# A change to a kernel

A Trainium2 kernel in Tile. Each change is traced through the code before it is run; then its result is given, and at the end why.

## The kernel

This version passes the check below. Parts that the changes do not touch are left out, as marked.

~~~python
from contextlib import ExitStack
import concourse.bass as bass
import concourse.tile as tile
from concourse import mybir
from concourse.masks import make_identity
from concourse._compat import with_exitstack
F32 = mybir.dt.float32
I32 = mybir.dt.int32
U8 = mybir.dt.uint8
AF = mybir.ActivationFunctionType
ALU = mybir.AluOpType
AX = mybir.AxisListType
PSUM = bass.MemoryType.PSUM
P = 128
BN_EPS = 0.001
LN_EPS = 1e-5
SLOPE = 0.2
NEG0 = -1e30
NEG = -9e15 / SLOPE
V_BIAS1, V_GAMMA1, V_BETA1, V_BIAS2, V_GAMMA2, V_BETA2, V_BW, V_A1, V_A2, V_L2, V_L3 = (
    0, 2, 4, 6, 7, 8, 9, 10, 11, 12, 16)
N_VECS = 20
BF16 = mybir.dt.bfloat16
F8 = mybir.dt.float8e4
U32 = mybir.dt.uint32
# ... lines 26 to 31 stand in the diff
    tc: tile.TileContext,
    x: bass.AP,
    adj: bass.AP,
    adjt: bass.AP,
    k1: bass.AP,
    k2: bass.AP,
    w1: bass.AP,
    vecs: bass.AP,
    b_w: bass.AP,
    b_a: bass.AP,
    out: bass.AP,
):
    nc = tc.nc
    B, N, D = x.shape
    assert D == P and N % 512 == 0
    C = N // P
    H = N // 512
    G = C // 4
    const = ctx.enter_context(tc.tile_pool(name="const", bufs=1))
    state = ctx.enter_context(tc.tile_pool(name="state", bufs=1))
    small = ctx.enter_context(tc.tile_pool(name="small", bufs=4))
    ps_big = ctx.enter_context(tc.tile_pool(name="ps_big", bufs=2, space=PSUM))
    ps_tr = ctx.enter_context(tc.tile_pool(name="ps_tr", bufs=2, space=PSUM))
    ps_acc = ctx.enter_context(tc.tile_pool(name="ps_acc", bufs=2, space=PSUM))
    ident = const.tile([P, P], F32, name="ident")
    make_identity(nc, ident)
    vec = const.tile([P, N_VECS], F32, name="vec")
    nc.sync.dma_start(vec, vecs)
# ... lines 60 to 65 left out
    bw_row = const.tile([P, D], F32, name="bw_row")
    nc.sync.dma_start(bw_row, b_w.to_broadcast([P, D]))
    ba_col = const.tile([P, 1], F32, name="ba_col")
    nc.sync.dma_start(ba_col, b_a.to_broadcast([P, 1]))
    a1_rep = const.tile([P, P], F32, name="a1_rep")
    nc.vector.tensor_copy(a1_rep, vec[:, V_A1:V_A1 + 1].to_broadcast([P, P]))
    neg_half = const.tile([P, C], F32, name="neg_half")
    nc.vector.memset(neg_half, -0.5)
    negm = const.tile([P, B * C], F32, name="negm")
    rsum = const.tile([P, B * C], F32, name="rsum")
    stats1 = const.tile([P, 2, B * H, 6], F32, name="stats1")
    stats2 = const.tile([P, B * H, 6], F32, name="stats2")
    hid = [state.tile([P, N], F32, name=f"hid{b}") for b in range(B)]
    def rsqrt(dst, var, eps, n):
        t = small.tile([P, C], F32, name="rs_t")
        nc.gpsimd.tensor_scalar(t[:, :n], var, eps, 1.0, ALU.add, ALU.mult)
        nc.gpsimd.tensor_tensor(dst, t[:, :n], neg_half[:, :n], ALU.pow)
    def transpose_to(dst, src):
        for g in range(G):
            pt = ps_tr.tile([P, 4, P], F32, name="pt")
            for k in range(4):
                c = 4 * g + k
                nc.tensor.transpose(pt[:, k, :], src[:, c * P:(c + 1) * P], ident)
            nc.scalar.copy(dst[:, 4 * g:4 * g + 4, :], pt)
    def batch_norm_affine(scale, shift, stats, bias, gamma, beta):
        mv = small.tile([P, 2], F32, name="bn_mv")
        nc.vector.bn_aggr(mv, stats)
        rstd = small.tile([P, 1], F32, name="bn_rstd")
        rsqrt(rstd, mv[:, 1:2], BN_EPS, 1)
        nc.vector.tensor_mul(scale, rstd, gamma)
        mean = small.tile([P, 1], F32, name="bn_mean")
        nc.vector.tensor_add(mean, mv[:, 0:1], bias)
        off = small.tile([P, 1], F32, name="bn_off")
        nc.vector.tensor_sub(off, bias, mean)
        nc.vector.scalar_tensor_tensor(shift, off, scale, beta, ALU.mult, ALU.add)
    with tc.tile_pool(name="l0", bufs=3) as l0, tc.tile_pool(name="wn", bufs=2) as wnp:
        def masked_logits(b, c, with_max):
            at = l0.tile([P, N], I32, name="at", bufs=4)
            nc.sync.dma_start(at, adjt[b, c * P:(c + 1) * P, :])
            pen = l0.tile([P, N], F32, name="pen", bufs=2)
            nc.vector.tensor_scalar(pen, at, 0.0, NEG0, ALU.is_equal, ALU.mult)
            lg = l0.tile([P, N], F32, name="lg")
            nc.vector.tensor_tensor(lg, at, pen, ALU.add)
            if with_max is not None:
                nc.vector.tensor_reduce(with_max, lg, AX.X, ALU.max)
            return lg
        for b in range(B):
            xn = l0.tile([P, C, D], F32, name="xn", bufs=2)
            nc.sync.dma_start(xn, x[b].rearrange("(c p) d -> p c d", p=P))
            for h in range(H):
                wn = wnp.tile([P, C, 512], F32, name="wn")
                for q in range(4):
                    c = 4 * h + q
                    col = b * C + c
                    mx = small.tile([P, 1], F32, name="mx")
                    lg = masked_logits(b, c, mx)
                    nc.vector.tensor_scalar(negm[:, col:col + 1], mx, -1.0, None, ALU.mult)
                    sm = small.tile([P, 1], F32, name="sm")
                    nc.scalar.activation(lg, lg, AF.Exp, bias=negm[:, col:col + 1], accum_out=sm)
                    rs = small.tile([P, 1], F32, name="rs")
                    nc.vector.reciprocal(rs, sm)
                    nc.vector.scalar_tensor_tensor(
                        rsum[:, col:col + 1], mx, 0.1 * NEG0, rs, ALU.is_gt, ALU.mult)
                    nc.vector.tensor_scalar(lg, lg, rsum[:, col:col + 1], None, ALU.mult)
                    transpose_to(wn[:, :, q * P:(q + 1) * P], lg)
                pz = ps_acc.tile([P, 512], F32, name="pacc")
                for i in range(C):
                    nc.tensor.matmul(pz, xn[:, i, :], wn[:, i, :], start=(i == 0), stop=(i == C - 1))
                cols = slice(h * 512, (h + 1) * 512)
                nc.vector.tensor_copy(hid[b][:, cols], pz)
                pr = ps_big.tile([P, 2, 512], F32, name="pbig")
                for s in range(2):
                    nc.tensor.matmul(pr[:, s, :], k1_sb[:, s * P:(s + 1) * P], hid[b][:, cols],
                                     start=True, stop=True)
                    nc.vector.bn_stats(stats1[:, s, b * H + h, :], pr[:, s, :])
        scale1 = const.tile([P, 2], F32, name="scale1")
        shift1 = const.tile([P, 2], F32, name="shift1")
        for s in range(2):
            batch_norm_affine(
                scale1[:, s:s + 1], shift1[:, s:s + 1], stats1[:, s].rearrange("p n k -> p (n k)"),
                vec[:, V_BIAS1 + s:V_BIAS1 + s + 1], vec[:, V_GAMMA1 + s:V_GAMMA1 + s + 1],
                vec[:, V_BETA1 + s:V_BETA1 + s + 1])
        for b in range(B):
            rbn = l0.tile([P, 2, N], F32, name="rbn", bufs=2)
            for h in range(H):
                cols = slice(h * 512, (h + 1) * 512)
                pr = ps_big.tile([P, 2, 512], F32, name="pbig")
                for s in range(2):
                    nc.tensor.matmul(pr[:, s, :], k1_sb[:, s * P:(s + 1) * P], hid[b][:, cols],
                                     start=True, stop=True)
                    nc.scalar.activation(rbn[:, s, cols], pr[:, s, :], AF.Identity,
                                         bias=shift1[:, s:s + 1], scale=scale1[:, s:s + 1])
            vn = l0.tile([P, C, D], F32, name="vn", bufs=2)
            for g in range(G):
                pv = ps_tr.tile([P, 4, P], F32, name="pt")
# ... lines 161 to 169 left out
            pp = [ps_acc.tile([P, 512], F32, name="pacc") for _ in range(H)]
# ... lines 171 to 176 left out
            for h in range(H):
                cols = slice(h * 512, (h + 1) * 512)
                nc.scalar.activation(hid[b][:, cols], pp[h], AF.Identity,
                                     bias=vec[:, V_BIAS2:V_BIAS2 + 1])
# ... lines 181 to 187 left out
    loads = ctx.enter_context(tc.tile_pool(name="loads", bufs=2))
    masks = ctx.enter_context(tc.tile_pool(name="masks", bufs=C))
    rows = ctx.enter_context(tc.tile_pool(name="rows", bufs=2))
    work = ctx.enter_context(tc.tile_pool(name="work", bufs=1))
    class Norm:
        def __init__(self):
            self.res = rows.tile([P, C, D], F32, name="res", bufs=1)
            self.mv = small.tile([P, C, 2], F32, name="ln_mv", bufs=2)
        def collect(self, c):
            st = small.tile([P, 6], F32, name="ln_st")
            nc.vector.bn_stats(st, self.res[:, c, :])
            nc.vector.bn_aggr(self.mv[:, c, :], st)
# ... lines 200 to 202 left out
            y = rows.tile([P, C, D], F32, name="xl")
# ... lines 204 to 208 left out
        norm = Norm()
        for g in range(G):
            pt = ps_tr.tile([P, 4, P], F32, name="pt")
# ... lines 212 to 218 left out
    def transposed(xl):
        xt = work.tile([P, N], F32, name="xt")
        transpose_to(xt.rearrange("p (c d) -> p c d", d=P), xl.rearrange("p c d -> p (c d)"))
        return xt
    def attention_layer(b, xin):
        xt = transposed(xin)
        ph = ps_big.tile([P, N], F32, name="pbig")
# ... lines 226 to 229 left out
        nc.scalar.activation(ht, ph, AF.Identity, bias=vec[:, V_BW:V_BW + 1])
        ps1 = ps_big.tile([P, N], F32, name="pbig")
# ... lines 232 to 234 left out
        s1 = work.tile([P, N], F32, name="s1")
        nc.scalar.copy(s1, ps1)
        ps2 = ps_tr.tile([P, 4, P], F32, name="pt")
# ... lines 238 to 242 left out
        hn = work.tile([P, C, D], F32, name="hn")
# ... lines 244 to 247 left out
        po = [ps_acc.tile([P, 512], F32, name="pacc") for _ in range(H)]
        for c in range(C):
            at = loads.tile([P, N], I32, name="adjt", bufs=3)
# ... lines 251 to 258 left out
            sm = small.tile([P, 1], F32, name="sm")
            nc.scalar.activation(e, e, AF.Exp, bias=nm, accum_out=sm)
            rs = small.tile([P, 1], F32, name="rs")
            nc.vector.reciprocal(rs, sm)
            hs = work.tile([P, D], F32, name="hs", bufs=2)
# ... lines 264 to 281 left out
    def relation_layer(xin, ms, v0):
        xt = transposed(xin)
        hw = []
        for k in range(4):
            t = work.tile([P, N], F32, name="hw", bufs=4)
            nc.scalar.mul(t, xt, vec[:, v0 + k:v0 + k + 1])
            hw.append(t)
        norm = Norm()
        def weights(c):
            e = work.tile([P, N], F32, name="e", bufs=3)
            nc.gpsimd.memset(e, NEG)
            for k in range(4):
                ps = ps_big.tile([P, N], F32, name="pbig")
                for h in range(H):
                    cols = slice(h * 512, (h + 1) * 512)
                    nc.tensor.matmul(ps[:, cols], hw[k][:, c * P:(c + 1) * P], xt[:, cols],
                                     start=True, stop=True)
                nc.vector.copy_predicated(e, ms[c][:, k, :], ps)
            nc.vector.scalar_tensor_tensor(e, e, SLOPE, e, ALU.mult, ALU.max)
            nm = small.tile([P, 1], F32, name="nm")
            nc.vector.tensor_reduce(nm, e, AX.X, ALU.max, negate=True)
            sm = small.tile([P, 1], F32, name="sm")
            nc.scalar.activation(e, e, AF.Exp, bias=nm, accum_out=sm)
            rs = small.tile([P, 1], F32, name="rs")
            nc.vector.reciprocal(rs, sm)
            return e, rs
        def combine(c, e, rs):
            et = work.tile([P, C, P], F32, name="et", bufs=2)
            transpose_to(et, e)
            po = ps_acc.tile([P, 512], F32, name="pacc")
            for m in range(C):
                nc.tensor.matmul(po[:, :D], et[:, m, :], xin[:, m, :], start=(m == 0),
                                 stop=(m == C - 1))
            nc.vector.scalar_tensor_tensor(norm.res[:, c, :], po[:, :D], rs, xin[:, c, :],
                                           ALU.mult, ALU.add)
            norm.collect(c)
        last = None
        for c in range(C):
            now = weights(c)
            if last is not None:
                combine(c - 1, *last)
            last = now
        combine(C - 1, *last)
        return norm.apply()
    for b in range(B):
        x0 = loads.tile([P, C, D], F32, name="x0")
        nc.sync.dma_start(x0, x[b].rearrange("(c p) d -> p c d", p=P))
        nc.scalar.activation(hid[b], hid[b], AF.Identity, bias=shift2, scale=scale2)
        xl = residual_of_transposed(hid[b], x0)
        xl = attention_layer(b, xl)
        ms = relation_masks(b)
        xl = relation_layer(xl, ms, V_L2)
        xl = relation_layer(xl, ms, V_L3)
        nc.gpsimd.dma_start(out[b].rearrange("(c p) d -> p c d", p=P), xl)
@with_exitstack
def fast_path(ctx, tc, x, adj, adjt, k1, k2, w1, vecs, b_w, b_a, out, bad):
    nc = tc.nc
    B, N, D = x.shape
    C = N // P
    H = N // 512
    G = C // 4
    const = ctx.enter_context(tc.tile_pool(name="fconst", bufs=1))
    small = ctx.enter_context(tc.tile_pool(name="fsmall", bufs=4))
    dram = ctx.enter_context(tc.tile_pool(name="fdram", bufs=1, space=bass.MemoryType.DRAM))
    ident = const.tile([P, P], F32, name="f_ident")
    make_identity(nc, ident)
    vec = const.tile([P, N_VECS], F32, name="f_vec")
    nc.sync.dma_start(vec, vecs)
# ... lines 350 to 353 left out
    w1a = const.tile([P, D + 1], F32, name="f_w1a")
    nc.sync.dma_start(w1a[:, :D], w1)
    bw_row = const.tile([P, D], F32, name="f_bw_row")
    nc.sync.dma_start(bw_row, b_w.to_broadcast([P, D]))
    ba_col = const.tile([P, 1], F32, name="f_ba_col")
    nc.sync.dma_start(ba_col, b_a.to_broadcast([P, 1]))
    neg_half = const.tile([P, C], F32, name="f_neg_half")
    nc.vector.memset(neg_half, -0.5)
    neg_shift = const.tile([P, 1], F32, name="f_neg_shift")
    nc.vector.memset(neg_shift, -SHIFT)
    sq_bias = const.tile([P, 1], F32, name="f_sq_bias")
    nc.vector.memset(sq_bias, -0.5)
    sums = const.tile([P, 3, B * C], F32, name="f_sums")
    squares = const.tile([P, B, C], F32, name="f_squares")
    people = dram.tile([B, P, N], F32, name="f_people")
    def rsqrt(dst, var, eps, n):
        t = small.tile([P, C], F32, name="f_rs_t")
        nc.gpsimd.tensor_scalar(t[:, :n], var, eps, 1.0, ALU.add, ALU.mult)
        nc.gpsimd.tensor_tensor(dst, t[:, :n], neg_half[:, :n], ALU.pow)
    srow = const.tile([P, B * C], F32, name="f_srow")
# ... lines 374 to 376 left out
    with tc.tile_pool(name="f_l0", bufs=2) as l0, tc.tile_pool(name="f_l0c", bufs=1) as l0c, \
            tc.tile_pool(name="f_l0p", bufs=6, space=PSUM) as l0p:
        K = D + 2
        xss, zss, zfs, yfs = [], [], [], []
        for i in range(2):
            xss.append(l0c.tile([P, C, 3, K], BF16, name=f"f_xs{i}"))
            nc.gpsimd.memset(xss[i][:, :, :, D:], 0.0)
            nc.gpsimd.memset(xss[i][:, :, 0, D:D + 1], 1.0)
            zss.append(l0c.tile([P, C, 3, K], BF16, name=f"f_zs{i}"))
            nc.gpsimd.memset(zss[i][:, :, :, D:], 0.0)
            zfs.append(l0c.tile([P, C, K], F32, name=f"f_zf{i}"))
            nc.gpsimd.memset(zfs[i][:, :, D:], 0.0)
            nc.gpsimd.memset(zfs[i][:, :, D:D + 1], 1.0)
            yfs.append(l0c.tile([P, C, K], F32, name=f"f_yf{i}"))
# ... lines 391 to 395 left out
        def gram(which, t):
            for c in range(C):
                nc.tensor.matmul(pg[:, which * K:(which + 1) * K], t[:, c, :D], t[:, c, :],
                                 start=False, stop=False)
        def split3(dst, src, n):
            rest = l0.tile([P, C, D + 1], F32, name="f_rest")
            nc.scalar.copy(dst[:, :, 0, :n], src)
            nc.vector.tensor_sub(rest[:, :, :n], src, dst[:, :, 0, :n])
            nc.scalar.copy(dst[:, :, 1, :n], rest[:, :, :n])
            nc.vector.tensor_sub(dst[:, :, 2, :n], rest[:, :, :n], dst[:, :, 1, :n])
        def load_adj(src, b, name):
            tiles = []
            for q in range(0, C, 2):
                t = l0.tile([P, 2, N], I32, name=name, bufs=6)
                nc.sync.dma_start(t, src[b, q * P:(q + 2) * P, :].rearrange("(c p) n -> p c n", p=P))
                tiles.append(t)
            return tiles
        def product(dst, tiles, moving):
            for c in range(C):
                pz = l0p.tile([P, 512], F32, name="f_pz")
                for j in range(C):
                    a8 = tiles[j // 2].bitcast(F8)
                    nc.tensor.matmul(
                        pz[:, :3 * K], a8[:, j % 2, c * 512:(c + 1) * 512:4],
                        moving[:, j].rearrange("p k d -> p (k d)"), start=(j == 0), stop=(j == C - 1))
                nc.vector.tensor_reduce(
                    dst[:, c, :D + 1], pz[:, :3 * K].rearrange("p (k d) -> p d k", k=3)[:, :D + 1, :],
                    AX.X, ALU.add)
# ... lines 424 to 427 left out
        def region(b):
            at = load_adj(adj, b, "f_at")
            xs, zs, zf = xss[b % 2], zss[b % 2], zfs[b % 2]
            if b + 1 < B:
                features(b + 1)
            zr = l0.tile([P, C, D + 1], F32, name="f_zr", bufs=1)
            for c in range(C):
                junk = l0.tile([P, N], BF16, name="f_junk", bufs=1)
                nc.scalar.activation(junk, at[c // 2][:, c % 2, :], AF.Square, bias=sq_bias,
                                     accum_out=squares[:, b, c:c + 1])
            product(zr, at, xs)
            cnt = small.tile([P, C], F32, name="f_cnt")
            nc.vector.tensor_scalar(cnt, zr[:, :, D], TINY, None, ALU.max)
            zw = l0.tile([P, C, D + 1], F32, name="f_zw", bufs=1)
            rs = zw[:, :, D]
            nc.vector.reciprocal(rs, cnt)
            rsb = zw[:, :, D:D + 1].to_broadcast([P, C, D])
            nc.vector.tensor_mul(zf[:, :, :D], zr[:, :, :D], rsb)
            nc.vector.tensor_mul(zw[:, :, :D], zf[:, :, :D], rsb)
            split3(zs, zw, D + 1)
            return zf, zs
        def spread(b, zf, zs):
            tiles = load_adj(adjt, b, "f_att")
            yf = yfs[b % 2]
            product(yf, tiles, zs)
            nc.gpsimd.tensor_copy(srow[:, b * C:(b + 1) * C], yf[:, :, D])
            nc.scalar.dma_start(people[b].rearrange("p (c d) -> p c d", d=D), yf[:, :, :D])
            gram(0, zf)
            return yf
        features(0)
        held, yf = None, None
        for b in range(B + 1):
            now = region(b) if b < B else None
            if yf is not None:
                gram(1, yf)
            yf = spread(b - 1, *held) if b else None
            held = now
# ... lines 465 to 473 stand in the diff
        nc.vector.tensor_mul(var, mean, mean)
        nc.vector.tensor_sub(var, square, var)
        rstd = small.tile([P, 1], F32, name="f_bn_rstd")
        rsqrt(rstd, var, BN_EPS, 1)
        nc.vector.tensor_mul(scale, rstd, gamma)
        off = small.tile([P, 1], F32, name="f_bn_off")
        nc.vector.tensor_mul(off, mean, scale)
        nc.vector.tensor_sub(shift, beta, off)
    def on_columns(name, *pairs):
        pt = ps_acc.tile([P, 512], F32, name="f_pacc")
        for i, (lhs, rhs) in enumerate(pairs):
            nc.tensor.matmul(pt[:, 0:1], lhs, rhs, start=(i == 0), stop=(i == len(pairs) - 1))
        dst = small.tile([P, 1], F32, name=name)
        nc.vector.tensor_copy(dst, pt[:, 0:1])
        return dst
    def on_rows(name, col):
        rep = small.tile([P, P], F32, name="f_rep")
        nc.vector.tensor_copy(rep, col.to_broadcast([P, P]))
        pt = ps_acc.tile([P, 512], F32, name="f_pacc")
        nc.tensor.matmul(pt[:, :P], rep, ident, start=True, stop=True)
        dst = const.tile([P, P], F32, name=name)
        nc.scalar.copy(dst, pt[:, :P])
        return dst
    nc.vector.tensor_scalar(grams, grams, total, None, ALU.mult)
    pt1 = ps_acc.tile([P, 512], F32, name="f_pacc")
    nc.tensor.matmul(pt1[:, :2 * D], grams[:, 0, :D], k1_sb, start=True, stop=True)
    kk = const.tile([P, 2 * D], F32, name="f_kk")
    nc.vector.tensor_tensor(kk, pt1[:, :2 * D], k1_sb, ALU.mult)
    k1t = const.tile([P, 2, P], F32, name="f_k1t")
    pk = ps_tr.tile([P, 4, P], F32, name="f_pt")
    for s in range(2):
        nc.tensor.transpose(pk[:, s, :], k1_sb[:, s * P:(s + 1) * P], ident)
    nc.scalar.copy(k1t, pk[:, 0:2, :])
# ... lines 507 to 509 left out
    for s in range(2):
        half = slice(s * P, (s + 1) * P)
        mean = on_columns("f_mean", (k1_sb[:, half], grams[:, 0, D:D + 1]))
        square = on_columns("f_square", (kk[:, half], ones[:, 0:1]))
        affine(scale1[:, s:s + 1], shift1[:, s:s + 1], mean, square,
               vec[:, V_GAMMA1 + s:V_GAMMA1 + s + 1], vec[:, V_BETA1 + s:V_BETA1 + s + 1])
        nc.vector.tensor_scalar(k2s[:, s, :], k2_sb[:, s, :], scale1[:, s:s + 1], None, ALU.mult)
    pm = ps_acc.tile([P, 512], F32, name="f_pacc")
    m = const.tile([P, D], F32, name="f_m")
    for s in range(2):
        nc.tensor.matmul(pm[:, :D], k1t[:, s, :], k2s[:, s, :], start=(s == 0), stop=(s == 1))
    nc.scalar.copy(m, pm[:, :D])
    row = on_columns("f_row", *((k2_sb[:, s, :], shift1[:, s:s + 1]) for s in range(2)))
    s2 = small.tile([P, B * C], F32, name="f_s2", bufs=1)
    ssum = small.tile([P, 2], F32, name="f_ssum")
    nc.vector.tensor_mul(s2, srow, srow)
    nc.vector.tensor_reduce(ssum[:, 0:1], srow, AX.X, ALU.add)
    nc.vector.tensor_reduce(ssum[:, 1:2], s2, AX.X, ALU.add)
    pss = ps_acc.tile([P, 512], F32, name="f_pacc")
    nc.tensor.matmul(pss[:, 0:2], ones, ssum, start=True, stop=True)
    sall = small.tile([P, 2], F32, name="f_sall")
    nc.vector.tensor_scalar(sall, pss[:, 0:2], total, None, ALU.mult)
    pt2 = ps_acc.tile([P, 512], F32, name="f_pacc")
    nc.tensor.matmul(pt2[:, :D], grams[:, 1, :D], m, start=True, stop=True)
    mm = const.tile([P, D], F32, name="f_mm")
    nc.vector.tensor_tensor(mm, pt2[:, :D], m, ALU.mult)
# ... lines 536 to 538 left out
    nc.vector.scalar_tensor_tensor(mean, row, sall[:, 0:1], mean, ALU.mult, ALU.add)
    nc.vector.tensor_scalar(cross, cross, 2.0, None, ALU.mult)
    nc.vector.scalar_tensor_tensor(cross, row, sall[:, 1:2], cross, ALU.mult, ALU.add)
    nc.vector.scalar_tensor_tensor(square, row, cross, square, ALU.mult, ALU.add)
    scale2 = const.tile([P, 1], F32, name="f_scale2")
    shift2 = const.tile([P, 1], F32, name="f_shift2")
    affine(scale2, shift2, mean, square, vec[:, V_GAMMA2:V_GAMMA2 + 1], vec[:, V_BETA2:V_BETA2 + 1])
    nc.vector.tensor_mul(row, row, scale2)
    scale2_rows = on_rows("f_scale2_rows", scale2)
    shift2_rows = on_rows("f_shift2_rows", shift2)
    row_rows = on_rows("f_row_rows", row)
    nc.vector.tensor_mul(m, m, scale2_rows)
    pw = ps_tr.tile([P, 4, P], F32, name="f_pt")
    nc.tensor.transpose(pw[:, 0, :], w1a[:, :D], ident)
    w1t = const.tile([P, P], F32, name="f_w1t")
    nc.scalar.copy(w1t, pw[:, 0, :])
    reps = const.tile([P, 2, P], F32, name="f_reps")
    nc.vector.tensor_copy(reps[:, 0, :], vec[:, V_A1:V_A1 + 1].to_broadcast([P, P]))
    nc.vector.tensor_copy(reps[:, 1, :], vec[:, V_BW:V_BW + 1].to_broadcast([P, P]))
    a12 = const.tile([P, 1], F32, name="f_a12")
    nc.vector.tensor_add(a12, vec[:, V_A1:V_A1 + 1], vec[:, V_A2:V_A2 + 1])
    pa = ps_acc.tile([P, 512], F32, name="f_pacc")
    nc.tensor.matmul(pa[:, 0:P], w1t, reps[:, 0, :], start=True, stop=True)
    wa1_rep = const.tile([P, P], F32, name="f_wa1_rep")
    nc.scalar.copy(wa1_rep, pa[:, 0:P])
    pb = ps_acc.tile([P, 512], F32, name="f_pacc")
    nc.tensor.matmul(pb[:, 0:1], w1t, vec[:, V_A2:V_A2 + 1], start=True, stop=True)
    nc.scalar.copy(w1a[:, D:D + 1], pb[:, 0:1])
    pd = ps_acc.tile([P, 512], F32, name="f_pacc")
    nc.tensor.matmul(pd[:, 0:1], reps[:, 1, :], a12, start=True, stop=True)
# ... lines 569 to 742 stand in the diff
    nc.vector.tensor_scalar(good[:, 0, :], flat, 1 / HIGH, None, ALU.is_ge)
    nc.vector.tensor_scalar(good[:, 1, :], flat, 1 / LOW, None, ALU.is_le)
    binary = const.tile([P, B * C], F32, name="f_binary")
    nc.vector.tensor_scalar(binary, squares.rearrange("p b c -> p (b c)"), 0.25 * N, None, ALU.is_equal)
    worst = const.tile([P, 2], F32, name="f_worst")
    nc.vector.tensor_reduce(worst[:, 0:1], good.rearrange("p k n -> p (k n)"), AX.X, ALU.min)
    nc.vector.tensor_reduce(worst[:, 1:2], binary, AX.X, ALU.min)
# ... lines 750 to 756 stand in the diff
    nc = tc.nc
    args = (x, adj, adjt, k1, k2, w1, vecs, b_w, b_a, out)
    with tc.tile_pool(name="flag", bufs=1) as flag:
        bad = flag.tile([1, 1], I32, name="bad")
        fast_path(tc, *args, bad)
        seen = nc.values_load(bad[0:1, 0:1], min_val=0, max_val=P)
        with tc.If(seen > 0):
            general_path(tc, *args)
def kernel(x, adj, L0_gnn_kernel_1, L0_gnn_bias_1, L0_gnn_gamma_1, L0_gnn_beta_1, L0_gnn_kernel_2,
           L0_gnn_bias_2, L0_gnn_gamma_2, L0_gnn_beta_2, L1_gnn_W, L1_gnn_b_W, L1_gnn_a1, L1_gnn_a2,
           L1_gnn_b_a, L2_gnn_a_0, L2_gnn_a_1, L2_gnn_a_2, L2_gnn_a_3, L3_gnn_a_0, L3_gnn_a_1,
           L3_gnn_a_2, L3_gnn_a_3):
    import numpy as np
    import concourse.bacc as bacc
    from concourse.bass_utils import run_bass_kernel_spmd
    vectors = [L0_gnn_bias_1, L0_gnn_gamma_1, L0_gnn_beta_1, L0_gnn_bias_2, L0_gnn_gamma_2,
               L0_gnn_beta_2, L1_gnn_b_W, L1_gnn_a1, L1_gnn_a2, L2_gnn_a_0, L2_gnn_a_1, L2_gnn_a_2,
               L2_gnn_a_3, L3_gnn_a_0, L3_gnn_a_1, L3_gnn_a_2, L3_gnn_a_3]
    vecs = np.concatenate([np.asarray(v).reshape(-1, P) for v in vectors]).T
    adj = np.asarray(adj)
    laid = {
        "x": np.asarray(x),
        "adj": adj,
        "adjt": adj.swapaxes(1, 2),
# ... lines 781 to 788 left out
    arrays, args = {}, []
    for name, a in laid.items():
        a = np.ascontiguousarray(a)
        arrays[f"in_{name}_dram"] = a
        args.append(nc.dram_tensor(f"in_{name}_dram", a.shape, mybir.dt.from_np(a.dtype),
                                   kind="ExternalInput").ap())
    args.append(nc.dram_tensor("out_0_dram", laid["x"].shape, F32, kind="ExternalOutput").ap())
    with tile.TileContext(nc) as tc:
        kernel_body(tc, *args)
    r = run_bass_kernel_spmd(nc, [arrays], core_ids=[0])
    return r.results[0]["out_0_dram"]
~~~

## The check

Each version is built for the chip and then run in the instruction-level simulator with its race detector on. The run must end, and the outputs must be finite and agree with the reference within bounds. A version can fail by a data race, a semaphore race, a deadlock, NaN or inf, wrong values, a read of memory that it has not written, or a refusal by the build. The simulator fills memory that was never written with NaN and refuses most reads of bytes that still belong to an earlier tile. Tile gives a tile its slot at its first write; tiles of one tag take their slots in the order in which the code first writes them, while other ready work may be reordered; a deadlock over slots is found when the kernel is built.

## Change 1, to the kernel above

~~~diff
--- before.py
+++ after.py
@@ -26,6 +26,90 @@
 TINY = 2.0 ** -9
 SHIFT = 40.0
 LOW, HIGH = 1e-26, 1e36
+ROWS = 5
+LANES = 2
+PE, ACT, DVE, POOL, SP = "PE", "ACT", "DVE", "POOL", "SP"
+class Plan:
+    HOP = 0.15
+    NEAR = 0.3
+    def __init__(self):
+        self.ops, self.classes, self.writer, self.readers = [], {}, {}, {}
+    def tiles(self, cls, tiles):
+        self.classes[cls] = tiles
+    def op(self, batch, engine, cost, fn, reads=(), writes=(), args=(), mods=(), take=None, late=0.0):
+        i = len(self.ops)
+        handle = ("handle", i) if take else None
+        reads = list(reads) + list(args)
+        writes = list(writes) + list(mods) + ([handle] if take else [])
+        deps = set()
+        for k in reads + writes:
+            if k in self.writer:
+                deps.add(self.writer[k])
+        for k in writes:
+            deps.update(self.readers.get(k, ()))
+        for k in reads:
+            self.readers.setdefault(k, []).append(i)
+        for k in writes:
+            self.writer[k] = i
+            self.readers[k] = []
+        deps.discard(i)
+        handles = ([handle] if take else []) + list(args) + list(mods)
+        self.ops.append((batch, engine, cost, fn, deps, take, handles, late))
+        return handle
+    def run(self):
+        n = len(self.ops)
+        users, last = [[] for _ in range(n)], {}
+        for i, op in enumerate(self.ops):
+            for d in op[4]:
+                users[d].append(i)
+            for h in op[6]:
+                last[h] = last.get(h, 0) + 1
+        waits = [len(op[4]) for op in self.ops]
+        ready = [0.0] * n
+        free = {cls: [(0.0, k) for k in range(len(t))] for cls, t in self.classes.items()}
+        where, clock, starts = {}, {}, [0.0] * n
+        pending = {}
+        for i in range(n):
+            if not waits[i]:
+                pending.setdefault(self.ops[i][1], []).append(i)
+        order = []
+        while len(order) < n:
+            best = None
+            for engine, group in pending.items():
+                for i in group:
+                    batch, _, _, _, _, take, _, _ = self.ops[i]
+                    at = max(clock.get(engine, 0.0), ready[i])
+                    if take:
+                        if not free[take]:
+                            continue
+                        at = max(at, min(free[take])[0])
+                    mark = (at // self.NEAR, batch, i)
+                    if best is None or mark < best[0]:
+                        best = (mark, at, i)
+            _, at, i = best
+            batch, engine, cost, _, _, take, handles, late = self.ops[i]
+            pending[engine].remove(i)
+            if take:
+                slot = min(free[take])
+                free[take].remove(slot)
+                where[handles[0]] = (take, slot[1])
+            end = at + cost + late
+            starts[i], clock[engine] = at, at + cost
+            order.append(i)
+            for h in handles:
+                last[h] -= 1
+                if not last[h]:
+                    cls, k = where[h]
+                    free[cls].append((end + self.HOP, k))
+            for u in users[i]:
+                waits[u] -= 1
+                hop = 0.0 if self.ops[u][1] == engine and not late else self.HOP
+                ready[u] = max(ready[u], end + hop)
+                if not waits[u]:
+                    pending.setdefault(self.ops[u][1], []).append(u)
+        for i in sorted(order, key=lambda i: starts[i]):
+            tiles = [self.classes[where[h][0]][where[h][1]] for h in self.ops[i][6]]
+            self.ops[i][3](*tiles)
 @with_exitstack
 def general_path(
     ctx: ExitStack,
@@ -465,9 +549,9 @@
         gram(1, yf)
         nc.tensor.matmul(pg[:, :2 * K], nothing[:, :P], nothing, start=False, stop=True)
         nc.scalar.copy(grams, pg[:, :2 * K].rearrange("p (k d) -> p k d", k=2))
-    ps_big = ctx.enter_context(tc.tile_pool(name="fps_big", bufs=2, space=PSUM))
-    ps_tr = ctx.enter_context(tc.tile_pool(name="fps_tr", bufs=2, space=PSUM))
-    ps_acc = ctx.enter_context(tc.tile_pool(name="fps_acc", bufs=2, space=PSUM))
+    between = ExitStack()
+    ps_tr = between.enter_context(tc.tile_pool(name="fps_tr", bufs=2, space=PSUM))
+    ps_acc = between.enter_context(tc.tile_pool(name="fps_acc", bufs=4, space=PSUM))
     total = 1.0 / (B * N)
     def affine(scale, shift, mean, square, gamma, beta):
         var = small.tile([P, 1], F32, name="f_bn_var")
@@ -569,174 +653,208 @@
     k0 = const.tile([P, 1], F32, name="f_k0")
     nc.vector.tensor_tensor(k0, pd[:, 0:1], ba_col, ALU.add)
     nc.vector.tensor_scalar(k0, k0, -0.8, None, ALU.mult)
-    loads = ctx.enter_context(tc.tile_pool(name="f_loads", bufs=1))
-    rows = ctx.enter_context(tc.tile_pool(name="f_rows", bufs=1))
-    work = ctx.enter_context(tc.tile_pool(name="f_work", bufs=2))
-    mats = ctx.enter_context(tc.tile_pool(name="f_mats", bufs=2 * C))
-    xls = [rows.tile([P, C, D + 1], F32, name=f"f_xl{i}") for i in range(4)]
-    for t in xls:
-        nc.gpsimd.memset(t[:, :, D:D + 1], 1.0)
-    def adj_rows(b, c):
-        at = loads.tile([P, N], I32, name="f_adjt", bufs=5)
-        nc.sync.dma_start(at, adjt[b, c * P:(c + 1) * P, :])
-        return at
-    class Layer:
-        def __init__(self, y):
-            self.y = y
-            self.res = work.tile([P, C, D], F32, name="f_res")
-            self.mv = small.tile([P, C, 2], F32, name="f_ln_mv")
-        def collect(self, c):
+    between.close()
+    ps_big = ctx.enter_context(tc.tile_pool(name="fps_big", bufs=1, space=PSUM))
+    ps_bank = ctx.enter_context(tc.tile_pool(name="fps_bank", bufs=1, space=PSUM))
+    lanes = ctx.enter_context(tc.tile_pool(name="f_lanes", bufs=1))
+    plan = Plan()
+    class Lane:
+        def __init__(self, i):
+            def tile(shape, name):
+                return lanes.tile(shape, F32, name=f"f_{name}_{i}")
+            self.rows = [tile([P, C, D + 1], f"rows{k}") for k in range(2)]
+            for t in self.rows:
+                nc.gpsimd.memset(t[:, :, D:D + 1], 1.0)
+            self.xt = tile([P, N], "xt")
+            self.hw = tile([P, N], "hw")
+            self.hn = tile([P, C, D], "hn")
+            self.e = [tile([P, N], f"e{k}") for k in range(2)]
+            self.mats = [tile([P, N], f"mat{c}") for c in range(C)]
+            self.mv = [tile([P, C, 2], f"mv{k}") for k in range(2)]
+            self.rstd = [tile([P, C], f"rstd{k}") for k in range(2)]
+            self.off = [tile([P, C], f"off{k}") for k in range(2)]
+            self.r = tile([P, C], "r")
+            self.sm = tile([P, C], "sm")
+    lane = [Lane(i) for i in range(LANES)]
+    plan.tiles("row", [lanes.tile([P, N], I32, name=f"f_adjt{i}") for i in range(ROWS)])
+    for cls, n in (("yn", 1), ("x0", 2), ("sr", 1)):
+        plan.tiles(cls, [lanes.tile([P, C, D], F32, name=f"f_{cls}{i}") for i in range(n)])
+    plan.tiles("big", [ps_big.tile([P, N], F32, name=f"f_pbig{i}") for i in range(2)])
+    plan.tiles("bank", [ps_bank.tile([P, 512], F32, name=f"f_pbank{i}") for i in range(4)])
+    def steps(b):
+        ln = lane[b % LANES]
+        def key(*name):
+            return (b % LANES, *name)
+        def keys(name, span):
+            return [key(name, i) for i in span]
+        def op(engine, cost, fn, reads=(), writes=(), **kw):
+            return plan.op(b, engine, cost, fn, reads, writes, **kw)
+        def fours(g):
+            return range(4 * g, 4 * g + 4)
+        def cols(g):
+            return slice(g * 512, (g + 1) * 512)
+        def adj_row(c, after):
+            return op(SP, 1.4, lambda t: nc.sync.dma_start(t, adjt[b, c * P:(c + 1) * P, :]),
+                      after, take="row", late=1.5)
+        def collect(t, v, c):
             st = small.tile([P, 6], F32, name="f_ln_st")
-            nc.vector.bn_stats(st, self.res[:, c, :])
-            nc.vector.bn_aggr(self.mv[:, c, :], st)
-        def norm(self, g):
+            nc.vector.bn_stats(st, t[:, c, :D])
+            nc.vector.bn_aggr(ln.mv[v][:, c, :], st)
+        def norm(v, g):
+            t, mv, rstd, off = ln.rows[v], ln.mv[v], ln.rstd[v], ln.off[v]
             four = slice(4 * g, 4 * g + 4)
-            rstd = small.tile([P, 4], F32, name="f_ln_rstd")
-            rsqrt(rstd, self.mv[:, four, 1], LN_EPS, 4)
-            off = small.tile([P, 4], F32, name="f_ln_off")
-            nc.vector.scalar_tensor_tensor(off, self.mv[:, four, 0], -1.0, rstd, ALU.mult, ALU.mult)
-            for k in range(4):
-                c = 4 * g + k
-                nc.scalar.activation(self.y[:, c, :D], self.res[:, c, :], AF.Identity,
-                                     bias=off[:, k:k + 1], scale=rstd[:, k:k + 1])
-    def transposed(xt, xl, g):
-        pt = ps_tr.tile([P, 4, P], F32, name="f_pt")
-        for k in range(4):
-            nc.tensor.transpose(pt[:, k, :], xl[:, 4 * g + k, :D], ident)
-        nc.scalar.copy(xt[:, g * 512:(g + 1) * 512], pt.rearrange("p k d -> p (k d)"))
-    def first_norm(b, y):
-        x0 = loads.tile([P, C, D], F32, name="f_x0")
-        nc.sync.dma_start(x0, x[b].rearrange("(c p) d -> p c d", p=P))
-        yn = loads.tile([P, C, D], F32, name="f_yn")
-        nc.sync.dma_start(yn, people[b].rearrange("p (c d) -> p c d", d=D))
-        base = loads.tile([P, C, D], F32, name="f_base")
-        nc.gpsimd.tensor_tensor(
-            base, srow[:, b * C:(b + 1) * C][:, :, None].to_broadcast([P, C, D]),
-            row_rows[:, None, :].to_broadcast([P, C, D]), ALU.mult)
-        nc.gpsimd.tensor_tensor(base, base, shift2_rows[:, None, :].to_broadcast([P, C, D]), ALU.add)
-        nc.gpsimd.tensor_tensor(base, base, x0, ALU.add)
-        yt = work.tile([P, N], F32, name="f_xt")
-        layer = Layer(y)
+            def scales():
+                neg = small.tile([P, 4], F32, name="f_ln_neg")
+                nc.gpsimd.tensor_scalar(neg, mv[:, four, 0], -1.0, 1.0, ALU.mult, ALU.mult)
+                rsqrt(rstd[:, four], mv[:, four, 1], LN_EPS, 4)
+                nc.gpsimd.tensor_tensor(off[:, four], neg, rstd[:, four], ALU.mult)
+            op(POOL, 1.9, scales, keys(f"mv{v}", fours(g)), [key(f"scale{v}", g)])
+            def scaled():
+                for c in fours(g):
+                    nc.scalar.activation(t[:, c, :D], t[:, c, :D], AF.Identity,
+                                         bias=off[:, c:c + 1], scale=rstd[:, c:c + 1])
+            op(ACT, 1.7, scaled, [key(f"scale{v}", g)], keys(f"rows{v}", fours(g)))
+        def turn(src, reads, g, **kw):
+            def fn(pt, *rest):
+                for k, c in enumerate(fours(g)):
+                    nc.tensor.transpose(pt[:, k * P:(k + 1) * P], src(c, *rest), ident)
+            return op(PE, 0.6, fn, reads, [key("xt", g)], take="bank", **kw)
+        def rows_turned(v, g):
+            return turn(lambda c: ln.rows[v][:, c, :D], keys(f"rows{v}", fours(g)), g)
+        def copied(pt, g, dst, name, scale=None):
+            def fn(t):
+                if scale is None:
+                    nc.scalar.copy(dst[:, cols(g)], t)
+                else:
+                    nc.scalar.mul(dst[:, cols(g)], t, scale)
+            op(ACT, 0.6, fn, [], [key(name, g)], args=[pt])
+        y = ln.rows[0]
+        yn = op(SP, 1.5, lambda t: nc.sync.dma_start(t, people[b].rearrange("p (c d) -> p c d", d=D)),
+                take="yn", late=2.0)
+        x0 = op(SP, 1.5, lambda t: nc.sync.dma_start(t, x[b].rearrange("(c p) d -> p c d", p=P)),
+                take="x0", late=2.0)
+        sr = op(POOL, 1.9, lambda t: nc.gpsimd.tensor_tensor(
+            t, srow[:, b * C:(b + 1) * C][:, :, None].to_broadcast([P, C, D]),
+            row_rows[:, None, :].to_broadcast([P, C, D]), ALU.mult), take="sr")
+        op(POOL, 2.4, lambda t: nc.gpsimd.tensor_tensor(
+            t, t, shift2_rows[:, None, :].to_broadcast([P, C, D]), ALU.add), mods=[x0])
+        op(POOL, 2.4, lambda t, u: nc.gpsimd.tensor_tensor(u, u, t, ALU.add), args=[sr], mods=[x0])
         for g in range(G):
-            four = slice(4 * g, 4 * g + 4)
-            transposed(yt, yn, g)
-            pt = ps_tr.tile([P, 4, P], F32, name="f_pt")
-            for k in range(4):
-                c = 4 * g + k
-                nc.tensor.matmul(pt[:, k, :], yt[:, c * P:(c + 1) * P], m, start=True, stop=True)
-            nc.vector.tensor_add(layer.res[:, four, :], pt, base[:, four, :])
-            for k in range(4):
-                layer.collect(4 * g + k)
-            layer.norm(g)
-            yield
-    def attention_layer(b, xl, y):
-        xt = work.tile([P, N], F32, name="f_xt")
-        ps1 = ps_big.tile([P, N], F32, name="f_pbig")
+            pt = turn(lambda c, t: t[:, c, :], [], g, args=[yn])
+            copied(pt, g, ln.xt, "xt")
+            def product(t, g=g):
+                for k, c in enumerate(fours(g)):
+                    nc.tensor.matmul(t[:, k * P:(k + 1) * P], ln.xt[:, c * P:(c + 1) * P], m,
+                                     start=True, stop=True)
+            pp = op(PE, 0.9, product, [key("xt", g)], take="bank")
+            def add(t, u, g=g, y=y):
+                four = slice(4 * g, 4 * g + 4)
+                nc.vector.tensor_add(y[:, four, :D], t.rearrange("p (k d) -> p k d", d=D), u[:, four, :])
+                for c in fours(g):
+                    collect(y, 0, c)
+            op(DVE, 2.6, add, [], keys("rows0", fours(g)) + keys("mv0", fours(g)), args=[pp, x0])
+            norm(0, g)
+        xl, y = ln.rows
+        u, u2, hn = ln.e[0], ln.e[1], ln.hn
+        hk = [key("hn", c // 4) for c in range(C)]
         for g in range(G):
-            transposed(xt, xl, g)
-            cols = slice(g * 512, (g + 1) * 512)
-            nc.tensor.matmul(ps1[:, cols], wa1_rep, xt[:, cols], start=True, stop=True)
-        u = work.tile([P, N], F32, name="f_u", bufs=1)
-        nc.scalar.activation(u, ps1, AF.Exp)
-        u2 = work.tile([P, N], F32, name="f_u2", bufs=1)
-        nc.scalar.activation(u2, ps1, AF.Exp, scale=SLOPE)
-        yield
-        hn = work.tile([P, C, D], F32, name="f_hn", bufs=1)
-        r = small.tile([P, C], F32, name="f_r", bufs=2)
+            copied(rows_turned(0, g), g, ln.xt, "xt")
+        def reps(t):
+            for g in range(G):
+                nc.tensor.matmul(t[:, cols(g)], wa1_rep, ln.xt[:, cols(g)], start=True, stop=True)
+        s1 = op(PE, 1.8, reps, keys("xt", range(G)), take="big")
+        op(ACT, 1.05, lambda t: nc.scalar.activation(u, t, AF.Exp), [], [key("e", 0)], args=[s1])
+        op(ACT, 1.05, lambda t: nc.scalar.activation(u2, t, AF.Exp, scale=SLOPE), [], [key("e", 1)],
+           args=[s1])
         for c0 in range(0, C, 3):
             n = min(3, C - c0)
-            ph = ps_tr.tile([P, 4, P], F32, name="f_pt")
-            phv = ph.rearrange("p k d -> p (k d)")[:, :3 * (D + 1)].rearrange("p (k d) -> p k d", k=3)
-            for k in range(n):
-                c = c0 + k
-                nc.tensor.matmul(phv[:, k, :], xt[:, c * P:(c + 1) * P], w1a, start=True, stop=True)
-            nc.vector.tensor_tensor(hn[:, c0:c0 + n, :], phv[:, :n, :D],
-                                    bw_row[:, None, :].to_broadcast([P, n, D]), ALU.add)
-            nc.scalar.activation(r[:, c0:c0 + n], phv[:, :n, D], AF.Exp, bias=k0, scale=-(1 - SLOPE))
-        yield
-        ee = []
-        sm = small.tile([P, C], F32, name="f_sm", bufs=2)
+            def view(t, n=n):
+                return t[:, :3 * (D + 1)].rearrange("p (k d) -> p k d", k=3)[:, :n, :]
+            def heads(t, c0=c0, n=n, view=view):
+                for k in range(n):
+                    nc.tensor.matmul(view(t)[:, k, :], ln.xt[:, (c0 + k) * P:(c0 + k + 1) * P], w1a,
+                                     start=True, stop=True)
+            ph = op(PE, 0.22 * n, heads, keys("xt", range(G)), take="bank")
+            op(ACT, 0.3, lambda t, c0=c0, n=n, view=view: nc.scalar.activation(
+                ln.r[:, c0:c0 + n], view(t)[:, :, D], AF.Exp, bias=k0, scale=-(1 - SLOPE)),
+                [], keys("r", range(c0, c0 + n)), args=[ph])
+            op(DVE, 0.2 * n, lambda t, c0=c0, n=n, view=view: nc.vector.tensor_tensor(
+                hn[:, c0:c0 + n, :], view(t)[:, :, :D],
+                bw_row[:, None, :].to_broadcast([P, n, D]), ALU.add),
+                [], sorted({hk[c0 + k] for k in range(n)}), args=[ph])
         rs = sums[:, 0, b * C:(b + 1) * C]
-        hs = work.tile([P, C, D], F32, name="f_hs", bufs=1)
         for c in range(C):
-            t = work.tile([P, N], F32, name="f_t")
-            nc.vector.scalar_tensor_tensor(t, u2, r[:, c:c + 1], u, ALU.mult, ALU.max)
-            e = mats.tile([P, N], F32, name="f_mat")
-            nc.vector.scalar_tensor_tensor(e, t, 1.0, adj_rows(b, c), ALU.mult, ALU.mult,
-                                           accum_out=sm[:, c:c + 1])
-            ee.append(e)
+            row = adj_row(c, [key("e", 0)] if c < 2 else [key("mat", c - 2)])
+            op(DVE, 1.3, lambda c=c: nc.vector.scalar_tensor_tensor(
+                ln.mats[c], u2, ln.r[:, c:c + 1], u, ALU.mult, ALU.max),
+                [key("e", 0), key("e", 1), key("r", c)], [key("mat", c)])
+            op(DVE, 1.35, lambda t, c=c: nc.vector.scalar_tensor_tensor(
+                ln.mats[c], ln.mats[c], 1.0, t, ALU.mult, ALU.mult, accum_out=ln.sm[:, c:c + 1]),
+                [], [key("mat", c), key("sm", c)], args=[row])
             if c % 4 == 3:
-                four = slice(c - 3, c + 1)
-                nc.vector.reciprocal(rs[:, four], sm[:, four])
-                nc.vector.tensor_mul(hs[:, four, :], hn[:, four, :],
-                                     rs[:, four, None].to_broadcast([P, 4, D]))
-            yield
-        layer = Layer(y)
+                def heads_over_sums(c=c):
+                    four = slice(c - 3, c + 1)
+                    nc.vector.reciprocal(rs[:, four], ln.sm[:, four])
+                    nc.vector.tensor_mul(hn[:, four, :], hn[:, four, :],
+                                         rs[:, four, None].to_broadcast([P, 4, D]))
+                op(DVE, 0.9, heads_over_sums, keys("sm", range(c - 3, c + 1)), [key("hn", c // 4)])
         for c in range(C):
-            po = ps_acc.tile([P, 512], F32, name="f_pacc")
-            for j in range(C):
-                nc.tensor.matmul(po[:, :D], ee[j][:, c * P:(c + 1) * P], hs[:, j, :],
-                                 start=(j == 0), stop=(j == C - 1))
-            nc.vector.scalar_tensor_tensor(layer.res[:, c, :], po[:, :D], 0.0, xl[:, c, :D],
-                                           ALU.max, ALU.add)
-            layer.collect(c)
+            def product(t, c=c):
+                for j in range(C):
+                    nc.tensor.matmul(t[:, :D], ln.mats[j][:, c * P:(c + 1) * P], hn[:, j, :],
+                                     start=(j == 0), stop=(j == C - 1))
+            po = op(PE, 1.75, product, keys("mat", range(C)) + keys("hn", range(G)), take="bank")
+            def add(t, c=c, xl=xl, y=y):
+                nc.vector.scalar_tensor_tensor(y[:, c, :D], t[:, :D], 0.0, xl[:, c, :D],
+                                               ALU.max, ALU.add)
+                collect(y, 1, c)
+            op(DVE, 0.75, add, [key("rows0", c)], [key("rows1", c), key("mv1", c)], args=[po])
             if c % 4 == 3:
-                layer.norm(c // 4)
-            yield
-    def relation_layer(b, which, xl, a, y):
-        xt = work.tile([P, N], F32, name="f_xt")
-        hw = work.tile([P, N], F32, name="f_hw")
-        for g in range(G):
-            transposed(xt, xl, g)
-            nc.scalar.mul(hw[:, g * 512:(g + 1) * 512], xt[:, g * 512:(g + 1) * 512], a)
-        yield
-        pm = []
-        for c in range(C):
-            ps = ps_big.tile([P, N], F32, name="f_pbig")
-            for h in range(H):
-                cols = slice(h * 512, (h + 1) * 512)
-                nc.tensor.matmul(ps[:, cols], hw[:, c * P:(c + 1) * P], xt[:, cols],
-                                 start=True, stop=True)
-            e1 = work.tile([P, N], F32, name="f_t")
-            nc.scalar.activation(e1, ps, AF.Exp, bias=neg_shift)
-            e2 = work.tile([P, N], F32, name="f_e2")
-            nc.scalar.activation(e2, ps, AF.Exp, bias=neg_shift, scale=SLOPE)
-            nc.vector.tensor_max(e1, e1, e2)
-            m_c = mats.tile([P, N], F32, name="f_mat")
-            nc.vector.tensor_mul(m_c, e1, adj_rows(b, c))
-            pm.append(m_c)
-            yield
-        layer = Layer(y)
-        rs = sums[:, which, b * C:(b + 1) * C]
-        for c in range(C):
-            po = ps_acc.tile([P, 512], F32, name="f_pacc")
-            for j in range(C):
-                nc.tensor.matmul(po[:, :D + 1], pm[j][:, c * P:(c + 1) * P], xl[:, j, :],
-                                 start=(j == 0), stop=(j == C - 1))
-            nc.vector.reciprocal(rs[:, c:c + 1], po[:, D:D + 1])
-            nc.vector.scalar_tensor_tensor(layer.res[:, c, :], po[:, :D], rs[:, c:c + 1],
-                                           xl[:, c, :D], ALU.mult, ALU.add)
-            layer.collect(c)
-            if c % 4 == 3:
-                layer.norm(c // 4)
-            yield
-    def batch(b):
-        ya, yb = xls[2 * (b % 2):2 * (b % 2) + 2]
-        yield from first_norm(b, ya)
-        yield from attention_layer(b, ya, yb)
-        yield from relation_layer(b, 1, yb, vec[:, V_L2:V_L2 + 1], ya)
-        yield from relation_layer(b, 2, ya, vec[:, V_L3:V_L3 + 1], yb)
-        nc.gpsimd.dma_start(out[b].rearrange("(c p) d -> p c d", p=P), yb[:, :, :D])
-    half = (2 + 2 + 2 * C + 2 * (1 + 2 * C)) // 2
-    active, started, steps = [], 0, 0
-    while active or started < B:
-        if started < B and steps % half == 0:
-            active.append(batch(started))
-            started += 1
-        for g in list(active):
-            if next(g, g) is g:
-                active.remove(g)
-        steps += 1
+                norm(1, c // 4)
+        for which, a in ((1, vec[:, V_L2:V_L2 + 1]), (2, vec[:, V_L3:V_L3 + 1])):
+            v = which % 2
+            xl, y = ln.rows[v], ln.rows[1 - v]
+            for g in range(G):
+                pt = rows_turned(v, g)
+                copied(pt, g, ln.xt, "xt")
+                copied(pt, g, ln.hw, "hw", a)
+            for c in range(C):
+                e, e2 = ln.mats[c], ln.e[c % 2]
+                row = adj_row(c, [key("xt", 0)] if c < 2 else [key("mat", c - 2)])
+                def scores(t, c=c):
+                    for g in range(G):
+                        nc.tensor.matmul(t[:, cols(g)], ln.hw[:, c * P:(c + 1) * P], ln.xt[:, cols(g)],
+                                         start=True, stop=True)
+                ps = op(PE, 1.75, scores, keys("hw", range(G)) + keys("xt", range(G)), take="big")
+                op(ACT, 1.1, lambda t, e=e: nc.scalar.activation(e, t, AF.Exp, bias=neg_shift),
+                   [], [key("mat", c)], args=[ps])
+                op(ACT, 1.1, lambda t, e2=e2: nc.scalar.activation(
+                    e2, t, AF.Exp, bias=neg_shift, scale=SLOPE), [], [key("e", c % 2)], args=[ps])
+                op(DVE, 1.22, lambda e=e, e2=e2: nc.vector.tensor_max(e, e, e2),
+                   [key("e", c % 2)], [key("mat", c)])
+                op(DVE, 1.22, lambda t, e=e: nc.vector.tensor_mul(e, e, t), [], [key("mat", c)],
+                   args=[row])
+            rs = sums[:, which, b * C:(b + 1) * C]
+            for c in range(C):
+                def product(t, c=c, xl=xl):
+                    for j in range(C):
+                        nc.tensor.matmul(t[:, :D + 1], ln.mats[j][:, c * P:(c + 1) * P], xl[:, j, :],
+                                         start=(j == 0), stop=(j == C - 1))
+                po = op(PE, 1.75, product, keys("mat", range(C)) + keys(f"rows{v}", range(C)), take="bank")
+                def add(t, c=c, xl=xl, y=y, rs=rs, v=v):
+                    nc.vector.reciprocal(rs[:, c:c + 1], t[:, D:D + 1])
+                    nc.vector.scalar_tensor_tensor(y[:, c, :D], t[:, :D], rs[:, c:c + 1], xl[:, c, :D],
+                                                   ALU.mult, ALU.add)
+                    collect(y, 1 - v, c)
+                op(DVE, 1.0, add, [key(f"rows{v}", c)], [key(f"rows{1 - v}", c), key(f"mv{1 - v}", c)],
+                   args=[po])
+                if c % 4 == 3:
+                    norm(1 - v, c // 4)
+        op(SP, 1.5, lambda y=y: nc.sync.dma_start(out[b].rearrange("(c p) d -> p c d", p=P), y[:, :, :D]),
+           keys(f"rows{1 - v}", range(C)), late=2.0)
+    for b in range(B):
+        steps(b)
+    plan.run()
     n = 3 * B * C
     flat = sums.rearrange("p l n -> p (l n)")
     good = const.tile([P, 2, n], F32, name="f_good")
@@ -750,7 +868,7 @@
     both = const.tile([P, 1], F32, name="f_both")
     nc.vector.tensor_mul(both, worst[:, 0:1], worst[:, 1:2])
     nc.vector.tensor_scalar(both, both, -1.0, 1.0, ALU.mult, ALU.add)
-    pf = ps_acc.tile([P, 512], F32, name="f_pacc")
+    pf = plan.classes["bank"][0]
     nc.tensor.matmul(pf[0:1, 0:1], both, ones[:, 0:1], start=True, stop=True)
     nc.vector.tensor_copy(bad, pf[0:1, 0:1])
 def kernel_body(tc, x, adj, adjt, k1, k2, w1, vecs, b_w, b_a, out):
~~~

### Trace

1. The diff, hunk by hunk.
   - Module level: `ROWS = 5`, `LANES = 2`, engine names, and a `Plan` class that records closures with keys and slot classes, then calls them in a modelled order.
   - PSUM pools: `ps_big` leaves the early part. `between` holds `fps_tr` (2 banks) and `fps_acc` (now 4 banks).
   - After `k0`: `between.close()`, new pools `fps_big` and `fps_bank`, and one SBUF pool `f_lanes`. Generators become `steps(b)` with deferred closures. `adjt`, `people`, `x`, `srow`, `sums` and `out` are touched through them.
   - Tail: `pf = plan.classes["bank"][0]`.

2. Shapes. `f_pbig` is `[P, N]` F32 in `bufs=2` beside 2 + 2 single-bank tiles in the passing code. With 8 banks, N can be at most 1024, and `load_adj`, `fours` and `c % 4` fit C = 8, G = H = 2. The figures below use N = 1024; B is not printed.

3. PSUM space. In the early part, 2 + 4 = 6 banks are live, with the layer-0 pools already left. `pd` is last read by `nc.vector.tensor_tensor(k0, pd[:, 0:1], ba_col, ALU.add)`, before `between.close()`. Afterwards two `f_pbig` tiles of 4 KiB take 4 banks and four `f_pbank` tiles take 4, which makes 8 of 8.

4. SBUF space. One lane holds rows 2 × 4128, xt, hw and hn at 4096 each, e 2 × 4096 and mats 8 × 4096, so 61,504 bytes plus a few hundred. Two lanes come to about 123 KB. The shared classes are 5 rows, 1 yn, 2 x0 and 1 sr, 9 × 4096 = 36,864. The sum is near 160 KB. The removed pools held 32,768 + 16,512 + 40,960 + 16,384 + 65,536 = 172,160 bytes, so the total shrinks.

5. Does the emission order respect slot reuse? Closures run by `sorted(order, key=lambda i: starts[i])`. A dependent has `ready[u] = max(ready[u], end + hop)`, and every cost is positive, so it starts strictly later. A slot is freed at `end + self.HOP` of the user scheduled last, which need not be the user ending last. The case to test is `ph`, read by ACT (cost 0.3) and DVE (0.4 to 0.6). Selected bins of 0.3 never go backwards, so if DVE starts inside a bin and ACT is picked later, ACT starts no earlier than that bin's beginning. The slot is then free 0.45 after the bin's beginning, past the DVE start. A new taker is emitted after both readers, and Tile orders the real accesses from that.

6. Can the planner run out of candidates, leaving `best` as None? `x0`, `yn` and `sr` have no key dependencies, so all batches compete with equal times and `mark` picks the lowest batch; they are granted in batch order. An adjacency row c waits on `key("mat", c - 2)`, whose writer is the multiply that releases row c-2. Each lane therefore holds at most 2 rows, 4 of 5 in all. `big` is released by two ACT operations that need no further slot, and bank users likewise end on ACT or DVE without taking another bank. No circular hold appears.

7. Keys against true accesses. `turn` writes `key("xt", g)`, then `copied` writes it, and `product` and `scores` read it. `hw` is written per g and read whole. The hn chunk at c0 = 3 writes both groups, since `hk` is c // 4. For a lane's reuse, batch b+2 writes rows1 only after the out DMA, which reads `keys(f"rows{1 - v}", range(C))` with v = 0 after the last layer, that is rows1 and `y` = rows1. These agree.

8. Deferred calls raise the question of late binding. Closures run in `plan.run()`, after every `steps(b)` has returned. `add` binds `xl=xl, y=y, rs=rs, v=v`; `scores` binds `c=c`; the exponent lambdas bind `e=e` and `e2=e2`. `hn`, `u`, `u2` and `ln` are assigned once per call, so a late look-up gives the intended tile. In the attention part:
   `def heads_over_sums(c=c):` … `nc.vector.reciprocal(rs[:, four], ln.sm[:, four])`.
   Here only `c` is bound. `rs` is a free variable of `steps`.

9. Following `rs` through one call: it is first `rs = sums[:, 0, b * C:(b + 1) * C]`. The layer loop then executes `rs = sums[:, which, b * C:(b + 1) * C]` with which = 1 and then 2. When `steps(b)` returns, the cell holds `sums[:, 2, ...]`. When `plan.run()` calls `heads_over_sums` for c = 3 and for c = 7, the reciprocals go to columns 0–3 and 4–7 of `sums[:, 2, b*C:]`. This holds for b = 0, a middle b and the last, since each call has its own cell ending the same way.

10. Consequences. The next line, `nc.vector.tensor_mul(hn[:, four, :], hn[:, four, :], rs[:, four, None]...)`, reads the same misplaced columns, so hn gets its right scale. Layer 3's `add`, emitted later, overwrites those columns with its own reciprocals. The attention output and the fast path's `out` are thus unharmed. Nothing writes `sums[:, 0, :]`: the removed attention layer was its printed writer, and no printed line memsets `sums` (`squares` has its own writer). Left-out lines 374 to 376 follow `srow`; no printed line shows them filling `sums`.

11. The reader is `flat = sums.rearrange("p l n -> p (l n)")`, then `nc.vector.tensor_scalar(good[:, 0, :], flat, 1 / HIGH, None, ALU.is_ge)` over all 3·B·C columns. The first B·C columns were never written by the kernel, so the simulator holds NaN there. This read occurs on every schedule.

12. Might the NaN be absorbed? If a comparison with NaN gives 0, `worst` becomes 0, `bad` becomes nonzero, and `general_path` rewrites `out` with right values. That would hide the fault numerically, but the check counts a read of unwritten memory itself as a failure. What VectorE returns for such a compare, the Trainium skill does not say.

13. Remaining places. The GpSimd operations in `scales` and on `x0` and `sr` have SBUF operands only, as the Trainium skill's PSUM page requires (GpSimd cannot reach PSUM). The ones column of each rows tile is written by the memset in `Lane`, and normalisation stops at `:D`. The three heads use 3 × 129 = 387 columns of one 512-column bank, and the relation products 129. `pf` reuses bank 0 in a pool still open, after all plan users were emitted.

14. Weighing. Slots, banks, keys and SBUF space close. The certain fault is the unbound `rs`: the attention third of `sums` is never written and is read in the final range test. The forecast is a failure by a read of never-written memory. A NaN report at that same instruction is a lesser possibility, and a pass through the fallback path is what remains.

Verdict before the run: it reads memory that it has not written, or goes out of bounds (chance of passing: 12 in 100).

### Result

The version read memory that it had not written, or went out of bounds.

~~~text
RuntimeError: Attempt to read data for sbuf tensor f_sums_90 (id: 17) accessed memory that's partially uninitialized
~~~

## Trying a fix

Steps 9 to 11 found this fault: "f_sums_90" is `sums`, and "partially uninitialized" is its `sums[:, 0, :]` third, read through `flat`. The number 17 is the tensor's id. The repair must bind the first `rs` in `heads_over_sums`; the other printed closures need no such change.

~~~diff
--- before.py
+++ after.py
@@ -793,5 +793,5 @@
                 [], [key("mat", c), key("sm", c)], args=[row])
             if c % 4 == 3:
-                def heads_over_sums(c=c):
+                def heads_over_sums(c=c, rs=rs):
                     four = slice(c - 3, c + 1)
                     nc.vector.reciprocal(rs[:, four], ln.sm[:, four])
~~~

With `rs=rs` bound at definition, the calls for c = 3 and c = 7 fill all eight attention columns of each batch, so all 3·B·C columns are written before `flat` is read. The operation passes no tiles, so the new default cannot be overridden; no space is added. What remains is a second fault hidden behind this read, in values or in a race. The agreement of keys, slots and banks found earlier makes that unlikely. Chance of passing: 90 in 100.

The patched version passed the check.

The run confirms that binding `rs` closes the uninitialized read and that no other fault shows under the check; the patched version was not run on a chip. The patch cures the fault: plane 0 of `sums` gets its attention reciprocals again. It adds no operation and gives up no part of the change. By the code, a name of its own for the layer loop's `rs` would do the same; that was not tried. The forecast's "eight" columns rest on the trace's N = 1024, which no printed line fixes.

## Why change 1 failed

The deciding rule is Python's late binding, read from the code: a free variable of a closure is looked up at the call, and `plan.run()` calls after every `steps(b)` has returned. Before the change, `attention_layer` ran its reciprocal inline, while `rs` was still plane 0, and `relation_layer` had an `rs` of its own. The refusal of the read is the simulator's rule.

On a chip (not run) the guard would judge stale SBUF bytes: it could enter `general_path` needlessly or miss an out-of-range attention sum. `hn` is still scaled correctly, so `out` on good inputs is not itself spoiled.

The trace in hindsight. Steps 8 and 9 decided the case, and their finding holds. Step 8 misnames one thing: `rs` is a local variable of `steps` and a free variable of `heads_over_sums`. Step 10 rested in part on left-out lines 374 to 376; the message settles that they do not fill `sums` completely.

Step 12's doubt, whether a NaN compare would be absorbed by the fallback, is settled for the simulator: the read itself is refused. Step 2's N = 1024 is an upper bound, not a printed shape, and the finding does not depend on it. The pass of the patched version bears out the weighing in step 14, which found no second fault.

To carry over. When immediate code is turned into closures run later, list each closure's free variables and check whether the enclosing function reassigns any of them before the call, as `rs` is here. Then check that every plane of a shared result tile still has a writer before its whole-tile read.
